# A change to a kernel

A Trainium2 kernel in raw Bass. Each change is traced through the code before it is run; then its result is given, and at the end why.

## The inputs

The reference program's inputs, by name, type and shape:

~~~text
x: float32 [12500, 128]
src: int32 [212500]
dst: int32 [212500]
edge_attr_128: float32 [212500, 128]
edge_weight: float32 [212500]
L0_gnn_eps: float32 []
L0_gnn_W1: float32 [128, 128]
L0_gnn_b1: float32 [128]
L0_gnn_W2: float32 [128, 128]
L0_gnn_b2: float32 [128]
L1_gnn_W1: float32 [128, 128]
L1_gnn_b1: float32 [128]
L1_gnn_W2: float32 [128, 128]
L1_gnn_b2: float32 [128]
L1_gnn_W3: float32 [128, 128]
L1_gnn_b3: float32 [128]
~~~

## The kernel

This version passes the check below.

~~~python
from contextlib import ExitStack
import numpy as np
import concourse.bass as bass
from concourse import mybir
F32 = mybir.dt.float32
BF16 = mybir.dt.bfloat16
I32 = mybir.dt.int32
ALU = mybir.AluOpType
ACT = mybir.ActivationFunctionType
AX_X = mybir.AxisListType.X
P = 128
T = 4
B = P * T
UNROLL = 4
LN2 = float(np.log(2.0))
LN_EPS = 1e-5
EXP_CAP = 2.0 ** 60
Z_CAP = 40.0
GAMMA = 128.0
ONSET, CUTOFF = 0.8, 1.0
EXP_LN_TABLES = 6
def fills(b, slot, ring, per):
    return per // ring * (b - slot) + per
def wait(engine, semaphore, count):
    if not isinstance(count, int) or count > 0:
        engine.wait_ge(semaphore, count)
def landed(n, slot, ring, per=16):
    return per * len(range(slot, n, ring))
def pipeline(engine, n, tail, step):
    head, whole = 2 * UNROLL, n - n % UNROLL
    for s in range(min(head, whole)):
        step(s, s % UNROLL)
    if head < whole:
        with engine.Fori(head // UNROLL, whole // UNROLL) as turn:
            for u in range(UNROLL):
                step(turn * UNROLL + u, u)
    for s in range(whole, n + tail):
        step(s, s % UNROLL)
def program(nc, x_rows, x_cols, src_t, dst_t, prev_t, next_t, dst_rows, base, dist_t, dist_rows,
            edge, mu, ident_in, iota_in, eps, W01, b01, W02, b02, W11, b11, W12, b12, W13, b13, out):
    NG = x_rows.shape[0]
    NB = edge.shape[0]
    NN = NG * B
    AW = NN + P + 1
    NC = NB * T
    CH = NC // T
    assert NB % UNROLL == 0 and CH <= B
    h0_dram = nc.dram_tensor("h0", (NN, P), F32, kind="Internal").ap()
    h1_dram = nc.dram_tensor("h1", (NN, P), F32, kind="Internal").ap()
    x1_dram = nc.dram_tensor("x1_cols", (NG, P, B), F32, kind="Internal").ap()
    filt_dram = nc.dram_tensor("filtered_edges", (NB, P, B), F32, kind="Internal").ap()
    with ExitStack() as ctx:
        def sb(name, shape, dt=F32):
            return ctx.enter_context(nc.sbuf_tensor(name, shape, dt))
        def sem(name):
            return ctx.enter_context(nc.semaphore(name))
        def sems(name, n):
            return [sem(f"{name}{i}") for i in range(n)]
        bank = [ctx.enter_context(nc.psum_tensor(f"bank{i}", [P, B], F32)) for i in range(8)]
        ident = sb("ident", [P, P])
        iota = sb("iota", [P, P])
        ones = sb("ones", [P, P])
        ones_bf = sb("ones_bf", [P, P], BF16)
        minus_bf = sb("minus_bf", [P, P], BF16)
        neg_mu = sb("neg_mu", [P, 1])
        one_eps = sb("one_eps", [P, 1])
        half_pi = sb("half_pi", [P, 1])
        ln_eps = sb("ln_eps", [P, 1])
        w01, w02, w11, w12, w13 = (sb(n, [P, P]) for n in ("w01", "w02", "w11", "w12", "w13"))
        c01, c02, c11, c12, c13 = (sb(n, [P, 1]) for n in ("c01", "c02", "c11", "c12", "c13"))
        c11m, c12m, c13m = (sb(n, [P, 1]) for n in ("c11m", "c12m", "c13m"))
        place = sb("place", [P, NB, T])
        end_place = sb("end_place", [P, NB, T])
        cut_start = sb("cut_start", [P, NC])
        cut_rest = sb("cut_rest", [P, NC])
        code = sb("code", [1, NB], I32)
        acc = sb("acc", [P, AW])
        ga = [sb(f"gathered{i}", [P, B]) for i in range(4)]
        eb = [sb(f"edges{i}", [P, B]) for i in range(4)]
        mb = [sb(f"message{i}", [P, B]) for i in range(2)]
        hot = [sb(f"hot{i}", [P, B]) for i in range(2)]
        spread = [sb(f"spread{i}", [P, B]) for i in range(4)]
        bf = [sb(f"basis{i}", [P, B]) for i in range(2)]
        pair = [sb(f"logs{i}", [P, 2 * B]) for i in range(2)]
        y1, y2 = [t[:, 0:B] for t in pair], [t[:, B:2 * B] for t in pair]
        a1 = [sb(f"hidden{i}", [P, B]) for i in range(2)]
        fo = [sb(f"filtered{i}", [P, B]) for i in range(2)]
        rest_rows, start_rows = mb, [sb(f"start_rows{i}", [P, B]) for i in range(2)]
        rest = bf + y1
        by_node = y1 + y2
        scan, scan_rows = fo, [sb(f"scan_rows{i}", [P, B]) for i in range(2)]
        src_i = sb("src_i", [P, NC + 4 * T], I32)
        idx = [sb(f"idx{i}", [P, T], I32) for i in range(4)]
        stats = [sb(f"stats{i}", [P, T, 6]) for i in range(2)]
        mv = [sb(f"mean_var{i}", [P, T, 2]) for i in range(4)]
        rstd = [sb(f"rstd{i}", [P, T]) for i in range(4)]
        newton = [sb(f"newton{i}", [P, T]) for i in range(4)]
        shift = [sb(f"shift{i}", [P, T]) for i in range(4)]
        dst_i = sb("dst_i", [P, NC], I32)
        prev_i = sb("prev_i", [P, NC], I32)
        next_i = sb("next_i", [P, NC], I32)
        dist_e = sb("dist_e", [P, NC])
        base_i = sb("base_i", [P, NB], I32)
        good = sb("good", [P, NB])
        first_in = sem("first_in")
        const_in = sem("const_in")
        src_in = sem("src_in")
        ends_set = sem("ends_set")
        setup_v = sem("setup_v")
        clamped = sem("clamped")
        cos_done = sem("cos_done")
        bad_ready = sem("bad_ready")
        bad_sum = sem("bad_sum")
        bad_read = sem("bad_read")
        bias_ready = sem("bias_ready")
        codes_ready = sem("codes_ready")
        cuts_ready = sem("cuts_ready")
        xa_in, xb_in, xc_in = sems("xa_in", 4), sems("xb_in", 4), sems("xc_in", 4)
        a_mv, a_rstd, a_shift, a_norm, a_turned, a_acc, a_log, a_newton = (sem("a_" + n) for n in (
            "mv", "rstd", "shift", "norm", "turned", "acc", "log", "newton"))
        b_hid, b_relu, b_mlp, b_x1, b_turned, b_mv, b_rstd, b_shift, b_norm, b_log, b_newton = (
            sem("b_" + n) for n in (
                "hid", "relu", "mlp", "x1", "turned", "mv", "rstd", "shift", "norm", "log", "newton"))
        c_z, c_cap, c_exp, c_log, c_ssp, c_sum = (sem("c_" + n) for n in (
            "z", "cap", "exp", "log", "ssp", "sum"))
        h0_out, h1_out = (sems(n, 2) for n in ("h0_out", "h1_out"))
        x1_out, out_out = (sems(n, 4) for n in ("x1_out", "out_out"))
        acc_ones = sem("acc_ones")
        gathers_due, edge_loops = sem("gathers_due"), sem("edge_loops")
        idx0_set, idx1_set, e_in = sem("idx0_set"), sem("idx1_set"), sems("e_in", 4)
        dist_in, g0_in, filt_out = sems("dist_in", 4), sems("g0_in", 4), sems("filt_out", 2)
        added, hot0, relu0, turned0, win0, acc0 = (sem(n) for n in (
            "added", "hot0", "relu0", "turned0", "win0", "acc0"))
        squared, basis = sem("squared"), sem("basis")
        z1_done, z2_done, exp_pair, cap_pair, log_pair, ssp1, ssp2 = (sem(n) for n in (
            "z1_done", "z2_done", "exp_pair", "cap_pair", "log_pair", "ssp1", "ssp2"))
        e_turned, filtered = sem("e_turned"), sem("filtered")
        f_in, g1_in = (sems(n, 4) for n in ("f_in", "g1_in"))
        masked, h_turned, start_done, rest_done, scanned = (sem(n) for n in (
            "masked", "h_turned", "start_done", "rest_done", "scanned"))
        scan_turned, scan_copied, hot1, win1, acc1 = (sem(n) for n in (
            "scan_turned", "scan_copied", "hot1", "win1", "acc1"))
        block = ctx.enter_context(nc.Block())
        first_consts = [(ident[:], ident_in), (one_eps[:], eps)]
        consts = [
            (dist_e[:], dist_t), (iota[:], iota_in), (neg_mu[:], mu),
            (w01[:], W01), (w02[:], W02), (w11[:], W11), (w12[:], W12), (w13[:], W13),
            (c01[:], b01), (c02[:], b02), (c11[:], b11), (c12[:], b12), (c13[:], b13),
            (dst_i[:], dst_t), (prev_i[:], prev_t), (next_i[:], next_t),
            (base_i[:], base),
        ]
        FIRST, CONSTS = 16 * len(first_consts), 16 * len(consts)
        def rows(tile):
            return tile[:].rearrange("p (t f) -> p t f", t=T)
        node_row, cap_column = bank[7][:, 0:P], bank[7][:, P:P + 1]
        def one_hot(engine, tile, places):
            return engine.tensor_tensor(rows(tile), node_row.unsqueeze(1).to_broadcast([P, T, P]),
                                        places.rearrange("p a t -> p (a t)").unsqueeze(2).to_broadcast([P, T, P]), ALU.is_equal)
        def in_edge_order(tile):
            return tile[:].rearrange("f (p t) -> f t p", t=T)
        def live(s, lag, n):
            return not isinstance(s, int) or 0 <= s - lag < n
        def logs(s, lag, k):
            first = 0 if live(s, lag, NB) else B
            last = 2 * B if live(s, lag + 2, NB) else B
            return pair[k][:, first:last]
        @block.sync
        def _(sp):
            def norm_x(s, u):
                if isinstance(s, int) and s == 1:
                    for tile, dram in first_consts:
                        sp.dma_start(tile, dram).then_inc(first_in, 16)
                if live(s, 0, NG):
                    wait(sp, a_norm, s - 3)
                    sp.dma_start(ga[u][:], x_rows[bass.ds(s, 1)].rearrange("a p c -> (a p) c")).then_inc(xa_in[u], 16)
                if live(s, 3, NG):
                    j, k = s - 3, (u - 3) % 2
                    wait(sp, a_norm, j + 1)
                    sp.dma_start(h0_dram[bass.ds(j * B, B), :].rearrange("(p t) f -> p (t f)", t=T),
                                 mb[k][:]).then_inc(h0_out[k], 16)
            pipeline(sp, NG, 3, norm_x)
            def edges_0(s, u):
                if live(s, 1, NB):
                    b, r = s - 1, (u - 1) % 4
                    wait(sp, squared, b - 3)
                    sp.dma_start(spread[r][:], dist_rows[bass.ds(b, 1)].rearrange("a c -> (a c)").partition_broadcast(P)).then_inc(dist_in[r], 16)
                if live(s, 2, NB):
                    b, r = s - 2, (u - 2) % 4
                    wait(sp, added, b - 3)
                    wait(sp, e_turned, b - 3)
                    sp.dma_start(eb[r][:], edge[bass.ds(b, 1)].rearrange("a p c -> (a p) c")).then_inc(e_in[r], 16)
                if live(s, 6, NB):
                    b, k = s - 6, u % 2
                    wait(sp, filtered, b + 1)
                    sp.dma_start(filt_dram[bass.ds(b, 1)].rearrange("a p c -> (a p) c"), fo[k][:]).then_inc(filt_out[k], 16)
            pipeline(sp, NB, 6, edges_0)
            def mlp_0(s, u):
                if live(s, 0, NG):
                    wait(sp, b_x1, s - 3)
                    sp.dma_start(eb[u][:], x_cols[bass.ds(s, 1)].rearrange("a p c -> (a p) c")).then_inc(xb_in[u], 16)
                if live(s, 4, NG):
                    j = s - 4
                    wait(sp, b_x1, j + 1)
                    sp.dma_start(x1_dram[bass.ds(j, 1)].rearrange("a p c -> (a p) c"), by_node[u][:]).then_inc(x1_out[u], 16)
                if live(s, 7, NG):
                    j, k = s - 7, (u - 7) % 2
                    wait(sp, b_norm, j + 1)
                    sp.dma_start(h1_dram[bass.ds(j * B, B), :].rearrange("(p t) f -> p (t f)", t=T),
                                 mb[k][:]).then_inc(h1_out[k], 16)
            sp.wait_ge(e_turned, NB)
            pipeline(sp, NG, 7, mlp_0)
            for k in range(2):
                sp.wait_ge(filt_out[k], 16 * NB // 2)
            def edges_1(s, u):
                if live(s, 0, NB):
                    r = u
                    wait(sp, rest_done, s - 3)
                    sp.dma_start(eb[r][:], filt_dram[bass.ds(s, 1)].rearrange("a p c -> (a p) c")).then_inc(f_in[r], 16)
            sp.wait_ge(b_x1, NG)
            pipeline(sp, NB, 0, edges_1)
            def last(s, u):
                if live(s, 0, NG):
                    wait(sp, c_sum, s - 3)
                    sp.dma_start(eb[u][:], x1_dram[bass.ds(s, 1)].rearrange("a p c -> (a p) c")).then_inc(xc_in[u], 16)
                if live(s, 2, NG):
                    j, r = s - 2, (u - 2) % 4
                    wait(sp, c_sum, j + 1)
                    sp.dma_start(out[bass.ds(j, 1)].rearrange("a p c -> (a p) c"), ga[r][:]).then_inc(out_out[r], 16)
            sp.wait_ge(rest_done, NB)
            for r in range(4):
                sp.wait_ge(x1_out[r], landed(NG, r, 4))
            pipeline(sp, NG, 2, last)
            for k in range(2):
                sp.wait_ge(h0_out[k], landed(NG, k, 2))
                sp.wait_ge(h1_out[k], landed(NG, k, 2))
            for r in range(4):
                sp.wait_ge(out_out[r], landed(NG, r, 4))
        @block.gpsimd
        def _(pool):
            def gather_0(s, u):
                wait(pool, idx0_set, s + 1)
                wait(pool, added, s - 3)
                pool.sem_inc(gathers_due, 1)
                for t in range(T):
                    pool.indirect_dma_start(
                        out=ga[u][:, t * P:(t + 1) * P], out_offset=None, in_=h0_dram,
                        in_offset=bass.IndirectOffsetOnAxis(ap=idx[u][:, t:t + 1], axis=0)).then_inc(g0_in[u], 16)
            pool.dma_start(src_i[:], src_t).then_inc(src_in, 16)
            for tile, dram in consts:
                pool.dma_start(tile, dram).then_inc(const_in, 16)
            pool.wait_ge(a_norm, NG)
            for k in range(2):
                pool.wait_ge(h0_out[k], landed(NG, k, 2))
            pipeline(pool, NB, 0, gather_0)
            def gather_1(s, u):
                wait(pool, idx1_set, s + 1)
                wait(pool, masked, s - 3)
                pool.sem_inc(gathers_due, 1)
                for t in range(T):
                    pool.indirect_dma_start(
                        out=ga[u][:, t * P:(t + 1) * P], out_offset=None, in_=h1_dram,
                        in_offset=bass.IndirectOffsetOnAxis(ap=idx[u][:, t:t + 1], axis=0)).then_inc(g1_in[u], 16)
            for g in range(NG):
                pool.wait_ge(b_hid, g + 1)
                nc.gpsimd.memset(acc[:, g * B + 1:(g + 1) * B + 1], 1.0).then_inc(acc_ones, 1)
            for k in range(2):
                pool.wait_ge(h1_out[k], landed(NG, k, 2))
            pipeline(pool, NB, 0, gather_1)
            def add_x1(s, u):
                wait(pool, c_ssp, s + 1)
                wait(pool, xc_in[u], fills(s, u, 4, 16))
                wait(pool, out_out[u], fills(s, u, 4, 16) - 16)
                nc.gpsimd.tensor_tensor(ga[u][:], by_node[u][:], eb[u][:], ALU.add).then_inc(c_sum, 1)
            pool.wait_ge(masked, NB)
            pipeline(pool, NG, 0, add_x1)
        @block.scalar
        def _(act):
            def exp_ln_tables():
                act.add_instruction(mybir.InstLoadActFuncSet(
                    name=nc.get_next_instruction_name(), engine=mybir.EngineType.Activation,
                    act_func_set_id=EXP_LN_TABLES))
            exp_ln_tables()
            act.wait_ge(ends_set, 1)
            def near_rstd(r, log_done, rstd_done, j):
                nc.scalar.activation(rstd[r][:], mv[r][:, :, 1], ACT.Ln, bias=ln_eps[:]).then_inc(log_done, 1)
                wait(act, log_done, j + 1)
                nc.scalar.activation(rstd[r][:], rstd[r][:], ACT.Exp, scale=-0.5).then_inc(rstd_done, 1)
            def norm(k, r, group):
                for t in range(T):
                    last = nc.scalar.activation(mb[k][:, t * P:(t + 1) * P], group[:, t * P:(t + 1) * P], ACT.Relu,
                                                bias=shift[r][:, t:t + 1], scale=rstd[r][:, t:t + 1])
                return last
            def norm_a(s, u):
                if live(s, 2, NG):
                    j, k = s - 2, u % 2
                    wait(act, a_shift, j + 1)
                    wait(act, h0_out[k], fills(j, k, 2, 16) - 16)
                    wait(act, a_turned, j - 1)
                    norm(k, (u - 2) % 4, ga[(u - 2) % 4]).then_inc(a_norm, 1)
                if live(s, 0, NG):
                    wait(act, a_mv, s + 1)
                    near_rstd(u, a_log, a_rstd, s)
            pipeline(act, NG, 2, norm_a)
            def edges_0(s, u):
                if live(s, 2, NB + 2):
                    wait(act, cap_pair, s - 1)
                    z = logs(s, 2, u % 2)
                    nc.scalar.activation(z, z, ACT.Ln, bias=0.5, scale=0.5).then_inc(log_pair, 1)
                if live(s, 2, NB):
                    b, k = s - 2, u % 2
                    wait(act, added, b + 1)
                    nc.scalar.activation(mb[k][:], mb[k][:], ACT.Relu).then_inc(relu0, 1)
                if live(s, 0, NB):
                    k = u % 2
                    wait(act, dist_in[u], fills(s, u, 4, 16))
                    wait(act, z1_done, s - 1)
                    nc.scalar.activation(bf[k][:], spread[u][:], ACT.Square, bias=neg_mu[:]).then_inc(squared, 1)
                if live(s, 1, NB):
                    b, k = s - 1, (u - 1) % 2
                    wait(act, z1_done, b + 1)
                    wait(act, ssp1, b - 1)
                    done = nc.scalar.activation(y1[k][:], bank[k][:], ACT.Exp, bias=c11[:])
                    if not live(s, 3, NB):
                        done.then_inc(exp_pair, 1)
                if live(s, 3, NB):
                    b, k = s - 3, (u - 3) % 2
                    wait(act, z2_done, b + 1)
                    wait(act, ssp2, b - 1)
                    nc.scalar.activation(y2[k][:], bank[2 + k][:], ACT.Exp, bias=c12[:]).then_inc(exp_pair, 1)
                if live(s, 0, NB):
                    k = u % 2
                    wait(act, squared, s + 1)
                    nc.scalar.activation(bf[k][:], bf[k][:], ACT.Exp, scale=-GAMMA).then_inc(basis, 1)
            act.wait_ge(bias_ready, 1)
            act.wait_ge(a_turned, NG)
            for k in range(2):
                act.wait_ge(h0_out[k], landed(NG, k, 2))
            pipeline(act, NB, 4, edges_0)
            def mlp_0(s, u):
                if live(s, 0, NG):
                    wait(act, b_hid, s + 1)
                    wait(act, b_mlp, s - 1)
                    nc.scalar.activation(bf[u % 2][:], bank[u % 2][:], ACT.Relu, bias=c01[:]).then_inc(b_relu, 1)
                if live(s, 4, NG):
                    j, k = s - 4, u % 2
                    wait(act, b_shift, j + 1)
                    wait(act, h1_out[k], fills(j, k, 2, 16) - 16)
                    norm(k, u, bank[4 + u]).then_inc(b_norm, 1)
                if live(s, 2, NG):
                    j, r = s - 2, (u - 2) % 4
                    wait(act, b_mv, j + 1)
                    near_rstd(r, b_log, b_rstd, j)
            act.wait_ge(win0, NB)
            pipeline(act, NG, 4, mlp_0)
            act.wait_ge(clamped, 1)
            nc.scalar.activation(cut_rest[:], cut_rest[:], ACT.Sin, bias=half_pi[:], scale=-float(np.pi)).then_inc(cos_done, 1)
            exp_ln_tables()
            def edges_1(s, u):
                if live(s, 3, NB):
                    b, k = s - 3, (u - 3) % 2
                    wait(act, scan_turned, b + 1)
                    wait(act, win1, b - 1)
                    nc.scalar.activation(scan_rows[k][:], bank[4 + k][:], ACT.Copy).then_inc(scan_copied, 1)
                if live(s, 0, NB):
                    k = u % 2
                    wait(act, g1_in[u], fills(s, u, 4, 64))
                    wait(act, h_turned, s - 1)
                    for t in range(T):
                        act.wait_ge(cuts_ready, 1)
                        nc.scalar.activation(start_rows[k][:, t * P:(t + 1) * P], ga[u][:, t * P:(t + 1) * P], ACT.Copy,
                                             scale=cut_start[:, bass.ds(s * T + t, 1)])
                        last = nc.scalar.activation(rest_rows[k][:, t * P:(t + 1) * P], ga[u][:, t * P:(t + 1) * P], ACT.Copy,
                                                    scale=cut_rest[:, bass.ds(s * T + t, 1)])
                    last.then_inc(masked, 1)
            act.wait_ge(b_norm, NG)
            for k in range(2):
                act.wait_ge(h1_out[k], landed(NG, k, 2))
            pipeline(act, NB, 3, edges_1)
            def last(s, u):
                wait(act, c_cap, s + 1)
                nc.scalar.activation(by_node[u][:], by_node[u][:], ACT.Exp).then_inc(c_exp, 1)
                wait(act, c_exp, s + 1)
                nc.scalar.activation(by_node[u][:], by_node[u][:], ACT.Ln, bias=0.5, scale=0.5).then_inc(c_log, 1)
            pipeline(act, NG, 0, last)
        @block.tensor
        def _(pe):
            def turn(out_bank, tile_of):
                for t in range(T):
                    last = nc.tensor.transpose(out_bank[:, t * P:(t + 1) * P], tile_of(t), ident[:])
                return last
            def turn_a(s, u):
                k = u % 2
                wait(pe, a_norm, s + 1)
                wait(pe, a_acc, s - 3)
                turn(bank[u], lambda t: mb[k][:, t * P:(t + 1) * P]).then_inc(a_turned, 1)
            pe.wait_ge(first_in, FIRST)
            pipeline(pe, NG, 0, turn_a)
            pe.wait_ge(bad_ready, 1)
            bad = cut_start
            for c in range(T):
                last = nc.tensor.matmul(bank[4 + c][:, 0:CH], ones[:], bad[:, c * CH:(c + 1) * CH],
                                        start=True, stop=True)
            last.then_inc(bad_sum, 1)
            def edges_0(s, u):
                if live(s, 1, NB):
                    b, k = s - 1, (u - 1) % 2
                    wait(pe, basis, b + 1)
                    wait(pe, ssp1, b - 1)
                    nc.tensor.matmul(bank[k][:], w11[:], bf[k][:], start=True, stop=True).then_inc(z1_done, 1)
                if live(s, 3, NB):
                    b, k = s - 3, (u - 3) % 2
                    wait(pe, ssp1, b + 1)
                    wait(pe, ssp2, b - 1)
                    nc.tensor.matmul(bank[2 + k][:], w12[:], a1[k][:], start=True, stop=True).then_inc(z2_done, 1)
                if live(s, 4, NB):
                    b, r = s - 4, u % 4
                    wait(pe, e_in[r], fills(b, r, 4, 16))
                    wait(pe, filtered, b)
                    turn(bank[4], lambda t: eb[r][:, t * P:(t + 1) * P]).then_inc(e_turned, 1)
                if live(s, 2, NB):
                    b, k = s - 2, u % 2
                    wait(pe, relu0, b + 1)
                    wait(pe, acc0, b)
                    turn(bank[5], lambda t: mb[k][:, t * P:(t + 1) * P])
                    wait(pe, hot0, b + 1)
                    for t in range(T):
                        last = nc.tensor.matmul(bank[6][:, k * P:(k + 1) * P], mb[k][:, t * P:(t + 1) * P],
                                                hot[k][:, t * P:(t + 1) * P], start=(t == 0), stop=(t == T - 1))
                    last.then_inc(win0, 1)
            pe.wait_ge(bad_read, 1)
            pe.wait_ge(a_acc, NG)
            pipeline(pe, NB, 4, edges_0)
            def mlp_0(s, u):
                if live(s, 0, NG):
                    k = u % 2
                    wait(pe, b_relu, s - 1)
                    nc.tensor.matmul(bank[k][:], w01[:], acc[:, bass.ds(s * B + 1, B)], start=True, stop=True).then_inc(b_hid, 1)
                if live(s, 1, NG):
                    j, k = s - 1, (u - 1) % 2
                    wait(pe, b_relu, j + 1)
                    wait(pe, b_x1, j - 1)
                    nc.tensor.matmul(bank[2 + k][:], w02[:], bf[k][:], start=True, stop=True).then_inc(b_mlp, 1)
                if live(s, 2, NG):
                    j, r = s - 2, (u - 2) % 4
                    wait(pe, b_x1, j + 1)
                    wait(pe, b_norm, j - 3)
                    turn(bank[4 + r], lambda t: in_edge_order(by_node[r])[:, t, :]).then_inc(b_turned, 1)
            pe.wait_ge(acc0, NB)
            pe.wait_ge(ssp2, NB)
            pipeline(pe, NG, 2, mlp_0)
            def edges_1(s, u):
                if live(s, 1, NB):
                    b, k = s - 1, (u - 1) % 2
                    wait(pe, masked, b + 1)
                    wait(pe, scanned, b - 1)
                    turn(bank[k], lambda t: start_rows[k][:, t * P:(t + 1) * P])
                    turn(bank[2 + k], lambda t: rest_rows[k][:, t * P:(t + 1) * P]).then_inc(h_turned, 1)
                if live(s, 2, NB):
                    b, k = s - 2, u % 2
                    wait(pe, scanned, b + 1)
                    wait(pe, scan_copied, b - 1)
                    turn(bank[4 + k], lambda t: scan[k][:, t * P:(t + 1) * P]).then_inc(scan_turned, 1)
                if live(s, 3, NB):
                    b, k = s - 3, (u - 3) % 2
                    window = bank[6][:, 0:P]
                    wait(pe, hot1, b + 1)
                    wait(pe, acc1, b)
                    nc.tensor.matmul(window, ones_bf[0:1, :], ones_bf[0:1, :], start=True, stop=False)
                    halves = hot[k][:].bitcast(BF16).rearrange("p (t w two) -> p t w two", t=T, two=2)
                    for t in range(T):
                        nc.tensor.matmul(window, minus_bf[:], halves[:, t, :, 1], start=False, stop=False)
                    wait(pe, scan_copied, b + 1)
                    for t in range(T):
                        last = nc.tensor.matmul(window, scan_rows[k][:, t * P:(t + 1) * P],
                                                hot[k][:, t * P:(t + 1) * P], start=False, stop=(t == T - 1))
                    last.then_inc(win1, 1)
            pe.wait_ge(b_norm, NG)
            pipeline(pe, NB, 3, edges_1)
            def last_product(s, u):
                wait(pe, c_ssp, s - 3)
                nc.tensor.matmul(bank[u][:], w13[:], acc[:, bass.ds(s * B + 1, B)], start=True, stop=True).then_inc(c_z, 1)
            pe.wait_ge(acc1, NB)
            pipeline(pe, NG, 0, last_product)
        @block.vector
        def _(dve):
            steps = [0]
            def link(ins):
                steps[0] += 1
                ins.then_inc(setup_v, 1)
                dve.wait_ge(setup_v, steps[0])
            V = nc.vector
            V.memset(half_pi[:], float(np.pi / 2))
            V.memset(ln_eps[:], LN_EPS)
            V.memset(ones[:], 1.0)
            V.memset(ones_bf[:], 1.0)
            V.memset(minus_bf[:], -1.0)
            V.memset(acc[:, 0:1], 0.0)
            V.memset(acc[:, NN + 1:AW], 0.0).then_inc(ends_set, 1)
            dve.wait_ge(first_in, FIRST)
            V.tensor_scalar(one_eps[:], one_eps[:], 1.0, None, ALU.add)
            def moments(j, k, r, group, mv_done, old_j, old_r, newton_done, shift_done):
                q, y = newton[old_r][:], rstd[old_r][:]
                for t in range(T):
                    if live(j, 0, NG):
                        V.bn_stats(stats[k][:, t, :], group[:, t * P:(t + 1) * P])
                    if live(old_j, 0, NG):
                        if t == 0:
                            V.scalar_tensor_tensor(q, mv[old_r][:, :, 1], LN_EPS, y, ALU.add, ALU.mult).then_inc(newton_done, 1)
                        else:
                            wait(dve, newton_done, old_j * 4 + t)
                        if t == 1:
                            V.tensor_tensor(q, q, y, ALU.mult).then_inc(newton_done, 1)
                        if t == 2:
                            V.tensor_scalar(q, q, -0.5, 1.5, ALU.mult, ALU.add).then_inc(newton_done, 1)
                        if t == 3:
                            V.tensor_tensor(y, y, q, ALU.mult).then_inc(newton_done, 1)
                if live(j, 0, NG):
                    dve.drain()
                    for t in range(T):
                        last = V.bn_aggr(mv[r][:, t, :], stats[k][:, t, :])
                    last.then_inc(mv_done, 1)
                if live(old_j, 0, NG):
                    wait(dve, newton_done, old_j * 4 + 4)
                    V.scalar_tensor_tensor(shift[old_r][:], mv[old_r][:, :, 0], -1.0, y, ALU.mult, ALU.mult).then_inc(shift_done, 1)
            def norm_a(s, u):
                if live(s, 4, NG):
                    j = s - 4
                    wait(dve, a_turned, j + 1)
                    V.tensor_scalar(acc[:, bass.ds(j * B + 1, B)].rearrange("f (p t) -> f t p", t=T),
                                    rows(bank[u]), one_eps[:], None, ALU.mult).then_inc(a_acc, 1)
                if live(s, 0, NG):
                    wait(dve, xa_in[u], fills(s, u, 4, 16))
                    wait(dve, a_norm, s - 3)
                if live(s, 1, NG):
                    wait(dve, a_rstd, s)
                moments(s, u % 2, u, ga[u], a_mv, s - 1, (u - 1) % 4, a_newton, a_shift)
            pipeline(dve, NG, 4, norm_a)
            dve.wait_ge(src_in, 16)
            for u in range(4):
                V.tensor_copy(idx[u][:], src_i[:, u * T:(u + 1) * T]).then_inc(idx0_set, 1)
            dve.wait_ge(const_in, CONSTS)
            V.tensor_scalar(neg_mu[:], neg_mu[:], -1.0, None, ALU.mult)
            V.tensor_scalar(c11m[:], c11[:], -LN2, None, ALU.add)
            V.tensor_scalar(c12m[:], c12[:], -LN2, None, ALU.add)
            V.tensor_scalar(c13m[:], c13[:], -LN2, None, ALU.add).then_inc(bias_ready, 1)
            flat_place, bad, base_e = place[:].rearrange("p b t -> p (b t)"), cut_start[:], base_i[:].unsqueeze(2).to_broadcast([P, NB, T])
            V.tensor_tensor(bad, dst_i[:], prev_i[:], ALU.is_lt)
            link(V.tensor_tensor(place[:], dst_i[:].rearrange("p (b t) -> p b t", t=T), base_e, ALU.subtract))
            link(V.scalar_tensor_tensor(bad, flat_place, 0.0, bad, ALU.is_lt, ALU.add))
            V.scalar_tensor_tensor(bad, flat_place, float(P - 1), bad, ALU.is_gt, ALU.add).then_inc(bad_ready, 1)
            dve.wait_ge(bad_sum, 1)
            per = NB // T
            for c in range(T):
                link(V.tensor_reduce(good[:, c * per:(c + 1) * per],
                                     bank[4 + c][:, 0:CH].rearrange("a (b t) -> a b t", t=T), AX_X, ALU.add))
            V.tensor_scalar(good[:], good[:], 0.5, None, ALU.is_lt).then_inc(bad_read, 1)
            dve.wait_ge(bad_read, 1)
            V.tensor_copy(node_row, iota[:])
            V.memset(cap_column, EXP_CAP)
            V.scalar_tensor_tensor(code[:], base_i[0:1, :], 1.0, good[0:1, :], ALU.add, ALU.mult).then_inc(codes_ready, 1)
            def code_of(b):
                return dve.value_load(code[0:1, bass.ds(b, 1)], min_val=0, max_val=AW - P)
            def into_acc(first, ready, window, one_edge, done):
                with dve.If(first >= 1):
                    ready()
                    window(acc[:, bass.ds(first, P)]).then_inc(done, 1)
                with dve.Else():
                    ready()
                    dve.sem_inc(edge_loops, 1)
                    for t in range(T):
                        with dve.Fori(0, P) as p:
                            one_edge(p, t)
                            dve.drain()
                    dve.drain().then_inc(done, 1)
            def node(b, p, t):
                n = dve.value_load(dst_rows[bass.ds(b, 1), bass.ds(p + t * P, 1)], min_val=0, max_val=NN - 1)
                return acc[:, bass.ds(n + 1, 1)]
            def edges_0(s, u):
                if live(s, 0, NB + 2):
                    wait(dve, exp_pair, s + 1)
                    z = logs(s, 0, u % 2)
                    V.scalar_tensor_tensor(z, z, EXP_CAP, cap_column.to_broadcast([P, z.shape[1]]), ALU.min, ALU.min).then_inc(cap_pair, 1)
                if live(s, 1, NB):
                    first = code_of(s - 1)
                if live(s, 0, NB):
                    k = u % 2
                    wait(dve, g0_in[u], fills(s, u, 4, 64))
                    V.tensor_copy(idx[u][:], src_i[:, bass.ds(s * T + 4 * T, T)]).then_inc(idx0_set, 1)
                    wait(dve, e_in[u], fills(s, u, 4, 16))
                    V.tensor_tensor(mb[k][:], ga[u][:], eb[u][:], ALU.add).then_inc(added, 1)
                    one_hot(V, hot[k], place[:, bass.ds(s, 1), :]).then_inc(hot0, 1)
                if live(s, 1, NB):
                    b, k = s - 1, (u - 1) % 2
                    def ready():
                        wait(dve, win0, b + 1)
                        wait(dve, acc0, b)
                    def window(columns):
                        return V.tensor_tensor(columns, columns, bank[6][:, k * P:(k + 1) * P], ALU.add)
                    def one_edge(p, t):
                        column = node(b, p, t)
                        V.tensor_tensor(column, column, bank[5][:, bass.ds(p + t * P, 1)], ALU.add)
                    into_acc(first, ready, window, one_edge, acc0)
                if live(s, 0, NB + 2):
                    wait(dve, log_pair, s + 1)
                if live(s, 2, NB):
                    b, k = s - 2, u % 2
                    wait(dve, filt_out[k], fills(b, k, 2, 16) - 16)
                    V.scalar_tensor_tensor(fo[k][:], bank[2 + k][:], c12m[:], y2[k][:], ALU.add, ALU.max).then_inc(ssp2, 1)
                if live(s, 0, NB):
                    k = u % 2
                    V.scalar_tensor_tensor(a1[k][:], bank[k][:], c11m[:], y1[k][:], ALU.add, ALU.max).then_inc(ssp1, 1)
                if live(s, 2, NB):
                    b, k = s - 2, u % 2
                    wait(dve, ssp2, b + 1)
                    wait(dve, e_turned, b + 1)
                    V.tensor_tensor(fo[k][:], fo[k][:], bank[4][:], ALU.mult).then_inc(filtered, 1)
            dve.wait_ge(codes_ready, 1)
            dve.wait_ge(a_acc, NG)
            for k in range(2):
                dve.wait_ge(h0_out[k], landed(NG, k, 2))
            pipeline(dve, NB, 2, edges_0)
            def mlp_0(s, u):
                if live(s, 0, NG):
                    k = u % 2
                    wait(dve, b_mlp, s + 1)
                    wait(dve, xb_in[u], fills(s, u, 4, 16))
                    wait(dve, b_turned, s - 3)
                    wait(dve, x1_out[u], fills(s, u, 4, 16) - 16)
                    V.scalar_tensor_tensor(by_node[u][:], bank[2 + k][:], c02[:], eb[u][:], ALU.add, ALU.add).then_inc(b_x1, 1)
                if live(s, 1, NG):
                    wait(dve, b_turned, s)
                    wait(dve, b_norm, s - 4)
                if live(s, 2, NG):
                    wait(dve, b_rstd, s - 1)
                r = (u - 1) % 4
                moments(s - 1, r % 2, r, bank[4 + r], b_mv, s - 2, (u - 2) % 4, b_newton, b_shift)
            for u in range(4):
                dve.wait_ge(g0_in[u], landed(NB, u, 4, 64))
                V.tensor_copy(idx[u][:], src_i[:, u * T:(u + 1) * T]).then_inc(idx1_set, 1)
            pipeline(dve, NG, 2, mlp_0)
            link(V.tensor_scalar(cut_rest[:], dist_e[:], ONSET, CUTOFF, ALU.max, ALU.min))
            V.tensor_scalar(cut_rest[:], cut_rest[:], -ONSET, 1.0 / (CUTOFF - ONSET), ALU.add, ALU.mult).then_inc(clamped, 1)
            starts, ends, flat_end = prev_i[:].bitcast(F32), next_i[:].bitcast(F32), end_place[:].rearrange("p b t -> p (b t)")
            by_batch = starts.rearrange("p (b t) -> p b t", t=T)
            link(V.tensor_tensor(starts, dst_i[:], prev_i[:], ALU.not_equal))
            V.tensor_tensor(by_batch, by_batch, good[:].unsqueeze(2).to_broadcast([P, NB, T]), ALU.mult)
            V.tensor_tensor(ends, dst_i[:], next_i[:], ALU.not_equal)
            dve.wait_ge(cos_done, 1)
            link(V.tensor_scalar(cut_rest[:], cut_rest[:], 1.0, 0.5, ALU.add, ALU.mult))
            link(V.scalar_tensor_tensor(cut_rest[:], dist_e[:], CUTOFF, cut_rest[:], ALU.is_le, ALU.mult))
            link(V.scalar_tensor_tensor(cut_rest[:], dist_e[:], ONSET, cut_rest[:], ALU.is_lt, ALU.max))
            link(V.tensor_tensor(cut_start[:], cut_rest[:], starts, ALU.mult))
            link(V.tensor_tensor(cut_rest[:], cut_rest[:], cut_start[:], ALU.subtract))
            V.scalar_tensor_tensor(flat_end, place[:].rearrange("p b t -> p (b t)"), 1.0, ends, ALU.add, ALU.mult).then_inc(cuts_ready, 1)
            dve.wait_ge(cuts_ready, 1)
            link(V.tensor_scalar(flat_end, flat_end, -1.0, None, ALU.add))
            def edges_1(s, u):
                if live(s, 4, NB):
                    first = code_of(s - 4)
                if live(s, 0, NB):
                    wait(dve, g1_in[u], fills(s, u, 4, 64))
                    V.tensor_copy(idx[u][:], src_i[:, bass.ds(s * T + 4 * T, T)]).then_inc(idx1_set, 1)
                if live(s, 2, NB):
                    b, k = s - 2, u % 2
                    wait(dve, win1, b - 1)
                    one_hot(V, hot[k], end_place[:, bass.ds(b, 1), :]).then_inc(hot1, 1)
                if live(s, 4, NB):
                    b, k, r = s - 4, u % 2, u % 4
                    def ready():
                        wait(dve, win1, b + 1)
                        wait(dve, acc1, b)
                    def window(columns):
                        return V.tensor_tensor(columns, columns, bank[6][:, 0:P], ALU.mult)
                    def one_edge(p, t):
                        column = node(b, p, t)
                        V.tensor_tensor(column, column, rest[r][:, bass.ds(p + t * P, 1)], ALU.mult)
                    into_acc(first, ready, window, one_edge, acc1)
                if live(s, 1, NB):
                    b, k, r = s - 1, (u - 1) % 2, (u - 1) % 4
                    wait(dve, h_turned, b + 1)
                    wait(dve, f_in[r], fills(b, r, 4, 16))
                    wait(dve, acc1, b - 3)
                    V.tensor_tensor(bank[k][:], bank[k][:], eb[r][:], ALU.mult).then_inc(start_done, 1)
                    V.tensor_tensor(rest[r][:], bank[2 + k][:], eb[r][:], ALU.mult).then_inc(rest_done, 1)
                    wait(dve, rest_done, b + 1)
                    wait(dve, scan_turned, b - 1)
                    V.tensor_tensor_scan(scan[k][:], rest[r][:], bank[k][:], 0.0, ALU.mult, ALU.add).then_inc(scanned, 1)
            dve.wait_ge(b_norm, NG)
            link(V.tensor_copy(node_row, iota[:]))
            dve.wait_ge(acc_ones, NG)
            for r in range(4):
                dve.wait_ge(x1_out[r], landed(NG, r, 4))
            pipeline(dve, NB, 4, edges_1)
            def last_group(s, u):
                if live(s, 0, NG):
                    wait(dve, c_z, s + 1)
                    wait(dve, c_sum, s - 3)
                    V.tensor_scalar(by_node[u][:], bank[u][:], c13[:], Z_CAP, ALU.add, ALU.min).then_inc(c_cap, 1)
                if live(s, 1, NG):
                    j, r = s - 1, (u - 1) % 4
                    wait(dve, c_log, j + 1)
                    V.scalar_tensor_tensor(by_node[r][:], bank[r][:], c13m[:], by_node[r][:], ALU.add, ALU.max).then_inc(c_ssp, 1)
            dve.wait_ge(masked, NB)
            pipeline(dve, NG, 1, last_group)
def kernel(x, src, dst, edge_attr_128, edge_weight, L0_gnn_eps, L0_gnn_W1, L0_gnn_b1, L0_gnn_W2,
           L0_gnn_b2, L1_gnn_W1, L1_gnn_b1, L1_gnn_W2, L1_gnn_b2, L1_gnn_W3, L1_gnn_b3):
    import concourse.bacc as bacc
    from concourse.bass_utils import run_bass_kernel_spmd
    x, src, dst, edge_attr_128, edge_weight = (np.asarray(a) for a in (x, src, dst, edge_attr_128, edge_weight))
    n_nodes, n_edges = x.shape[0], src.shape[0]
    groups = -(-(n_nodes + 1) // B)
    batches = -(-n_edges // (UNROLL * B)) * UNROLL
    nodes, edges = groups * B, batches * B
    def padded(a, n, fill):
        out = np.full((n,) + a.shape[1:], fill, a.dtype)
        out[:a.shape[0]] = a
        return out
    xp = padded(x, nodes, 0)
    srcp = padded(src, edges, 0)
    dstp = padded(dst, edges, n_nodes)
    dstp = dstp.reshape(batches, B)
    before = np.full_like(dstp, -1)
    before[:, 1:] = dstp[:, :-1]
    after = np.full_like(dstp, -1)
    after[:, :-1] = dstp[:, 1:]
    dist = padded(edge_weight, edges, 0).reshape(batches, B)
    edge = padded(edge_attr_128, edges, 0).reshape(batches, T, P, P).transpose(0, 2, 1, 3).reshape(batches, P, T * P)
    def by_edge(a):
        return a.reshape(batches, T, P).transpose(2, 0, 1).reshape(P, batches * T)
    arrays = {
        "x_rows": xp.reshape(groups, P, T * P),
        "x_cols": xp.reshape(groups, B, P).transpose(0, 2, 1),
        "src_t": np.pad(by_edge(srcp), ((0, 0), (0, 4 * T))),
        "dst_t": by_edge(dstp), "prev_t": by_edge(before), "next_t": by_edge(after),
        "dst_rows": dstp,
        "base": np.broadcast_to(dstp[:, 0], (P, batches)),
        "dist_t": by_edge(dist),
        "dist_rows": dist,
        "edge": edge,
        "mu": np.linspace(0.0, 1.0, P, dtype=np.float32).reshape(P, 1),
        "ident": np.eye(P, dtype=np.float32),
        "iota": np.broadcast_to(np.arange(P, dtype=np.float32), (P, P)),
        "eps": np.broadcast_to(np.asarray(L0_gnn_eps).reshape(1, 1), (P, 1)),
        "W01": L0_gnn_W1, "b01": np.asarray(L0_gnn_b1).reshape(P, 1),
        "W02": L0_gnn_W2, "b02": np.asarray(L0_gnn_b2).reshape(P, 1),
        "W11": L1_gnn_W1, "b11": np.asarray(L1_gnn_b1).reshape(P, 1),
        "W12": L1_gnn_W2, "b12": np.asarray(L1_gnn_b2).reshape(P, 1),
        "W13": L1_gnn_W3, "b13": np.asarray(L1_gnn_b3).reshape(P, 1),
    }
    arrays = {name: np.ascontiguousarray(a) for name, a in arrays.items()}
    nc = bacc.Bacc("TRN2", target_bir_lowering=False, num_devices=1)
    args = [nc.dram_tensor("in_" + name, a.shape, mybir.dt.from_np(a.dtype), kind="ExternalInput").ap()
            for name, a in arrays.items()]
    out = nc.dram_tensor("out_cols", (groups, P, B), F32, kind="ExternalOutput").ap()
    program(nc, *args, out)
    got = run_bass_kernel_spmd(nc, [{"in_" + name: a for name, a in arrays.items()}], core_ids=[0])
    cols = got.results[0]["out_cols"]
    return cols.transpose(0, 2, 1).reshape(nodes, P)[:n_nodes]
~~~

## The check

Each version is built for the chip and then run in the instruction-level simulator with its race detector on. The run must end, and the outputs must be finite and agree with the reference within bounds. A version can fail by a data race, a semaphore race, a deadlock, NaN or inf, wrong values, a read of memory that it has not written, or a refusal by the build. The simulator fills memory that was never written with NaN and refuses most reads of bytes that still belong to an earlier tile.

## Change 1, to the kernel above

~~~diff
--- before.py
+++ after.py
@@ -129,8 +129,8 @@
         gathers_due, edge_loops = sem("gathers_due"), sem("edge_loops")
         idx0_set, idx1_set, e_in = sem("idx0_set"), sem("idx1_set"), sems("e_in", 4)
         dist_in, g0_in, filt_out = sems("dist_in", 4), sems("g0_in", 4), sems("filt_out", 2)
-        added, hot0, relu0, turned0, win0, acc0 = (sem(n) for n in (
-            "added", "hot0", "relu0", "turned0", "win0", "acc0"))
+        added, hot0, relu0, e_copied, win0, acc0 = (sem(n) for n in (
+            "added", "hot0", "relu0", "e_copied", "win0", "acc0"))
         squared, basis = sem("squared"), sem("basis")
         z1_done, z2_done, exp_pair, cap_pair, log_pair, ssp1, ssp2 = (sem(n) for n in (
             "z1_done", "z2_done", "exp_pair", "cap_pair", "log_pair", "ssp1", "ssp2"))
@@ -186,7 +186,7 @@
                     sp.dma_start(spread[r][:], dist_rows[bass.ds(b, 1)].rearrange("a c -> (a c)").partition_broadcast(P)).then_inc(dist_in[r], 16)
                 if live(s, 2, NB):
                     b, r = s - 2, (u - 2) % 4
-                    wait(sp, added, b - 3)
+                    wait(sp, e_copied, b - 3)
                     wait(sp, e_turned, b - 3)
                     sp.dma_start(eb[r][:], edge[bass.ds(b, 1)].rearrange("a p c -> (a p) c")).then_inc(e_in[r], 16)
                 if live(s, 6, NB):
@@ -310,6 +310,11 @@
                     b, k = s - 2, u % 2
                     wait(act, added, b + 1)
                     nc.scalar.activation(mb[k][:], mb[k][:], ACT.Relu).then_inc(relu0, 1)
+                if live(s, 1, NB):
+                    b, r = s - 1, (u - 1) % 4
+                    wait(act, e_in[r], fills(b, r, 4, 16))
+                    wait(act, added, b)
+                    nc.scalar.activation(bank[5][:], eb[r][:], ACT.Copy).then_inc(e_copied, 1)
                 if live(s, 0, NB):
                     k = u % 2
                     wait(act, dist_in[u], fills(s, u, 4, 16))
@@ -421,7 +426,6 @@
                     b, k = s - 2, u % 2
                     wait(pe, relu0, b + 1)
                     wait(pe, acc0, b)
-                    turn(bank[5], lambda t: mb[k][:, t * P:(t + 1) * P])
                     wait(pe, hot0, b + 1)
                     for t in range(T):
                         last = nc.tensor.matmul(bank[6][:, k * P:(k + 1) * P], mb[k][:, t * P:(t + 1) * P],
@@ -560,13 +564,25 @@
             V.scalar_tensor_tensor(code[:], base_i[0:1, :], 1.0, good[0:1, :], ALU.add, ALU.mult).then_inc(codes_ready, 1)
             def code_of(b):
                 return dve.value_load(code[0:1, bass.ds(b, 1)], min_val=0, max_val=AW - P)
-            def into_acc(first, ready, window, one_edge, done):
+            blocks, turned = scan_rows[0], start_rows[0]
+            def turn_blocks(tile):
+                Q = 32
+                V.transpose(blocks[:], tile[:])
+                dve.drain()
+                for q in range(4):
+                    for c in range(4):
+                        V.tensor_copy(rows(turned)[c * Q:(c + 1) * Q, :, q * Q:(q + 1) * Q],
+                                      rows(blocks)[q * Q:(q + 1) * Q, :, c * Q:(c + 1) * Q])
+                dve.drain()
+            def into_acc(first, ready, window, one_edge, done, prepare=None):
                 with dve.If(first >= 1):
                     ready()
                     window(acc[:, bass.ds(first, P)]).then_inc(done, 1)
                 with dve.Else():
                     ready()
                     dve.sem_inc(edge_loops, 1)
+                    if prepare is not None:
+                        prepare()
                     for t in range(T):
                         with dve.Fori(0, P) as p:
                             one_edge(p, t)
@@ -586,8 +602,8 @@
                     k = u % 2
                     wait(dve, g0_in[u], fills(s, u, 4, 64))
                     V.tensor_copy(idx[u][:], src_i[:, bass.ds(s * T + 4 * T, T)]).then_inc(idx0_set, 1)
-                    wait(dve, e_in[u], fills(s, u, 4, 16))
-                    V.tensor_tensor(mb[k][:], ga[u][:], eb[u][:], ALU.add).then_inc(added, 1)
+                    wait(dve, e_copied, s + 1)
+                    V.tensor_tensor(mb[k][:], ga[u][:], bank[5][:], ALU.add).then_inc(added, 1)
                     one_hot(V, hot[k], place[:, bass.ds(s, 1), :]).then_inc(hot0, 1)
                 if live(s, 1, NB):
                     b, k = s - 1, (u - 1) % 2
@@ -598,8 +614,8 @@
                         return V.tensor_tensor(columns, columns, bank[6][:, k * P:(k + 1) * P], ALU.add)
                     def one_edge(p, t):
                         column = node(b, p, t)
-                        V.tensor_tensor(column, column, bank[5][:, bass.ds(p + t * P, 1)], ALU.add)
-                    into_acc(first, ready, window, one_edge, acc0)
+                        V.tensor_tensor(column, column, turned[:, bass.ds(p + t * P, 1)], ALU.add)
+                    into_acc(first, ready, window, one_edge, acc0, lambda: turn_blocks(mb[k]))
                 if live(s, 0, NB + 2):
                     wait(dve, log_pair, s + 1)
                 if live(s, 2, NB):
~~~

### Trace

1. The diff, hunk by hunk.
 - Semaphore `turned0` is renamed `e_copied`.
 - SP `edges_0`: the reload of `eb[r]` waits on `e_copied` in place of `added`.
 - ACT `edges_0`: a new Copy of `eb[r]` into the whole of `bank[5]`, incrementing `e_copied`.
 - PE `edges_0`: the transpose of `mb[k]` into `bank[5]` is removed; its waits `relu0` and `acc0` stay.
 - DVE: `blocks` is `scan_rows[0]` and `turned` is `start_rows[0]`. `turn_blocks` is new, and `into_acc` takes `prepare`.
 - DVE add: waits `e_copied`, reads `ga[u]` and `bank[5]`, writes `mb[k]`.
 - DVE `one_edge`: reads `turned` in place of `bank[5]`.

2. Does the `eb` ring still close? SP at b waits `e_copied` b-3 and `e_turned` b-3. For b=4 both are 1, so batch 0 was copied and transposed before slot 0 is refilled. At b=9 both are 6, which covers batch 5 in slot 1. DVE no longer reads `eb` in this phase. For the next phase SP waits `e_turned` NB. The last turn on PE waits `filtered` NB-1, incremented in DVE step NB, after the step NB-1 add that waited `e_copied` NB. The reuse is ordered.

3. Are the counts of the copy right? ACT step 1 has b=0, r=0: `fills(0,0,4,16)` is 16 and `added` is not waited for. Step 5 has b=4, r=0: 4*4+16=32, `added` 4. In the loop with u=0, r is 3 and b=4*turn-1, giving 16*turn. The last is step NB, b=NB-1, inside the tail of 4. Each ring semaphore has one outstanding fill, because the next load on it waits for the copy.

4. Can the new ACT wait close a cycle? DVE step s needs `exp_pair` s+1 and `e_copied` s+1, both from ACT step s+1. That ACT step starts with `cap_pair` s (DVE step s-1), Relu on `added` s (step s-1), then the copy on `added` s. At s=0, ACT step 1 copies without waiting for DVE. At s=5, ACT step 6 needs added=5 from DVE step 4. The load of batch 5 needs `e_turned` 2, batch 1 at PE step 5, which asks for `basis` 5 from ACT step 4 and `ssp1` 3 from DVE step 2. The end of DVE step 4 needs batch 2 turned at PE step 6, which asks for `basis` 6 from ACT step 5. None asks for ACT step 6. At s=NB-1, ACT step NB copies the last batch after added=NB-1. No cycle appears.

5. Is steady-state use of `bank[5]` ordered? ACT writes batch b after `added` b, when the DVE read of b-1 is complete; DVE reads after `e_copied` b+1. PE does not write this bank inside `edges_0` any more. ACT and DVE alternate. The fp32 write of 512 columns fills exactly one 2 KiB bank, and ACT may write PSUM. The DVE add has one PSUM input, the number that the Trainium skill's "PSUM — Partial Sum Buffer" allows.

6. Who used `bank[5]` before the first copy? PE, after `pe.wait_ge(bad_ready, 1)`, runs matmuls for c=0..3 into `bank[4 + c][:, 0:CH]`; c=1 is `bank[5]`. Then DVE waits `bad_sum`, reduces `bank[4 + c][:, 0:CH]`, again `bank[5]` at c=1, and increments `bad_read` after that. Does ACT's first copy wait for either?
 - Before the pipeline ACT waits `bias_ready` 1, `a_turned` NG and `h0_out`. `bias_ready` is incremented by the `c13m` instruction, ahead of all the `bad` arithmetic and hence of `bad_ready`.
 - ACT step 0 waits `dist_in[0]` and its own `squared`; `z1_done` has count -1, so it is skipped.
 - ACT step 1: the Ln and Relu blocks are not live. The copy waits `e_in[0]` 16; `wait(act, added, 0)` emits nothing. `z1_done` 1, which would carry PE's `bad_read` wait, stands below the copy.

7. Does `e_in[0]` bring the order indirectly? SP issues that load in step 2 with b-3 = -3, so neither wait is emitted. SP's earlier waits are `a_norm` up to NG. `dist_in[0]` comes from SP step 1 and `h0_out` from stores that wait only `a_norm`. None follows `bad_ready`, `bad_sum` or `bad_read`. `a_turned` NG comes from PE before the `bad_ready` wait. So ACT's Copy into all 512 columns of `bank[5]` has no ordering with PE's write of its first CH columns, nor with DVE's read of them.

8. Was this gap present before? The old first writer of `bank[5]` in `edges_0` was PE, behind `pe.wait_ge(bad_read, 1)`. ACT's earliest bank access, the Exp reading `bank[0]`, followed `z1_done` 1 and thus also that wait. The moved writer lost the cover. The skill's PSUM page says that different engines on one bank and quadrant at once collide in hardware, so this also matters beyond the byte overlap.

9. Is the fallback transpose sound? DVE transposes 32×32 blocks, and block (q,c) of `blocks` is copied to (c,q) of `turned`, both as 32-partition slices with the t dimension kept. That is the full transpose per tile. Drains stand between the writes and the reads. `ready()` waits `win0` b+1, which follows `relu0` b+1, so `mb[k]` is final. All of `blocks` is written before it is read.

10. Are the borrowed tiles free? `scan_rows[0]` and `start_rows[0]` are next written by ACT in `edges_1`, after `b_norm` NG, which follows PE's `acc0` NB wait. `acc0` follows the loops through a drain. PE's later turns into `bank[5]` follow the same wait. These are closed.

11. Weighing. Ring counts, the wait cycle, operands and the transposed contents close. The first ACT copy against the bad-order check's matmul and reduction in `bank[5]` stays open in the wait graph whatever the timing. A race detector should report it before any value matters; wrong sums in `good` would be only the timing-dependent consequence. The forecast is a data race on `bank[5]`.

Verdict before the run: it fails with a data race (chance of passing: 5 in 100).

### Result

The version failed with a data race.

~~~text
PsumBankConflict: PSUM bank conflict (core 0): PE WRITE(bank5) and the earlier Activation WRITE(bank5) both use PSUM bank 5, partitions 0-31, and nothing orders them: the earlier instruction is Activation instruction #153 and engine PE is only synchronized with Activation instructions through #150.
Prior Instruction I-1356 : ACT Activation wait:S[e_in0]>=16 out=[dt.float32@bank5_set:[[512, 128], [1, 512]]] in=[dt.float32@edges0_set:[[512, 128], [1, 512]], 0, 1, 0] func=ActivationFunctionType.Copy  update:S[e_copied]++1
Current Instruction I-2324 :  PE Matmult out=[dt.float32@bank5_set:[[512, 128], [1, 416]]] in=[dt.float32@cut_start_set+416:[[1664, 128], [1, 416]], dt.float32@ones_set:[[128, 128], [1, 128]]] start_tensor_calc=True stop_tensor_calc=True tile_size=(128, 128) tile_position=(0, 0) 
~~~

## Trying a fix

Steps 6 and 7 found it. I-2324 is the check's `c=1` matmul: 416 columns of `bank5` from `cut_start_set+416`. I-1356, Activation #153, is the first Copy; PE is synchronized only through Activation #150. ACT needs `bad_read` before that Copy, covering matmul and reduction alike.

~~~diff
--- before.py
+++ after.py
@@ -338,4 +338,5 @@
                     nc.scalar.activation(bf[k][:], bf[k][:], ACT.Exp, scale=-GAMMA).then_inc(basis, 1)
             act.wait_ge(bias_ready, 1)
+            act.wait_ge(bad_read, 1)
             act.wait_ge(a_turned, NG)
             for k in range(2):
~~~

`bad_read` rises after the linked reductions, which follow `bad_sum` and PE's matmuls, so both earlier users of `bank[5]` precede the Copy. No cycle arises: DVE and PE reach `bad_read` with inputs and earlier-phase counts, none from ACT `edges_0`. No count changes. The remaining risk is a hidden fault in `turn_blocks` or the borrowed tiles, or a refusal of the block transpose; the recount of both tiles closes, so passing is likely. Chance of passing: 86 in 100.

The patched version passed the check.

The run confirms that `act.wait_ge(bad_read, 1)` orders the first Copy after the check's matmul and reduction, with no deadlock; the patched version was not run on a chip. It cures the fault and keeps the whole change. It gives up overlap: the Square and Exp of ACT step 0, which touch no bank, also wait for `bad_read`. `bias_ready` is now implied, since DVE raises it earlier.

## Why change 1 failed

The rule comes from the message: two engines may not use one PSUM bank on the same partitions unless something orders them. Before the change, the first writer of `bank[5]` in `edges_0` was PE, behind its own `pe.wait_ge(bad_read, 1)`.

A chip is exposed too. In the order reported, the matmul overwrites the batch 0 copy in the columns it writes, and DVE adds the check's sums instead. If the copy lands between matmul and reduction, `good` is computed from edge data. The Trainium skill's "PSUM — Partial Sum Buffer" adds that simultaneous access raises `PSUM_COLLISION` and that colliding ScalarE writes are mostly dropped.

The trace in hindsight. Steps 6 and 7 decided it, and they hold: neither ACT's waits nor the chain behind `e_in[0]` reaches `bad_ready`, `bad_sum` or `bad_read`. Step 8 rightly names the lost cover. Step 4 says "None asks for ACT step 6", and that is false: the end of DVE step 4 waits for `log_pair` 5, which the Ln of ACT step 6 raises. Its conclusion stands, because that Ln comes before the Copy and asks only for `cap_pair` 5 from the start of DVE step 4, and the Copy asks for `added` 5, which DVE step 4 raises before its `log_pair` wait.

The message confirms the PE against ACT pair. It does not name the DVE read of steps 7 and 11, which the same added wait orders. The patched version keeps the `eb` ring, the copy counts and `turn_blocks`, and its pass agrees with the conclusions of steps 2 to 5 in the simulator.

To carry over. When the first use of a PSUM bank in a phase, a write or a read, moves to another engine, list the bank's earlier users, including indexed ones such as `bank[4 + c]`, and check that the new engine's first trip, where low-count waits emit nothing, is ordered after their last write and read, directly or through a chain of waits.
